# A change to a kernel

A Trainium2 kernel in Tile. Each change is traced through the code before it is run; then its result is given, and at the end why.

## The inputs

From the reference program:

~~~python
kernel_name = 'mk_conv_attn_hybrid_d4_conv_nchw256_086e31'
~~~

The reference program's inputs, by name, type and shape:

~~~text
x: float32 [8, 256, 32, 32]
L0_conv_norm1_w: float32 [256]
L0_conv_norm1_b: float32 [256]
L0_conv_norm2_w: float32 [256]
L0_conv_norm2_b: float32 [256]
L0_conv_gamma1: float32 [256, 1, 1]
L0_conv_gamma2: float32 [256, 1, 1]
L0_conv_qkv_w: float32 [512, 256]
L0_conv_qkv_g: float32 [512]
L0_conv_qkv_b: float32 [512]
L0_conv_qkv_m: float32 [512]
L0_conv_qkv_v: float32 [512]
L0_conv_pe_w: float32 [256, 1, 3, 3]
L0_conv_pe_g: float32 [256]
L0_conv_pe_b: float32 [256]
L0_conv_pe_m: float32 [256]
L0_conv_pe_v: float32 [256]
L0_conv_proj_w: float32 [256, 256]
L0_conv_proj_g: float32 [256]
L0_conv_proj_b: float32 [256]
L0_conv_proj_m: float32 [256]
L0_conv_proj_v: float32 [256]
L0_conv_pi_w: float32 [1024, 256]
L0_conv_dw_w: float32 [1024, 1, 3, 3]
L0_conv_fft_p: float32 [256, 1, 1, 8, 5]
L0_conv_po_w: float32 [256, 512]
L1_conv_w1: float32 [64, 256]
L1_conv_g1: float32 [64]
L1_conv_b1: float32 [64]
L1_conv_w_off: float32 [18, 64, 3, 3]
L1_conv_w_def: float32 [64, 64, 3, 3]
L1_conv_w3: float32 [256, 64]
L1_conv_g3: float32 [256]
L1_conv_b3: float32 [256]
L2_attn_Wq: float32 [256, 256]
L2_attn_bq: float32 [256]
L2_attn_Wk: float32 [256, 256]
L2_attn_bk: float32 [256]
L2_attn_Wv: float32 [256, 256]
L2_attn_bv: float32 [256]
L2_attn_W1: float32 [256, 256]
L2_attn_b1: float32 [256]
L2_attn_W2: float32 [256, 256]
L2_attn_b2: float32 [256]
L2_attn_g_ln: float32 [256]
L2_attn_beta_ln: float32 [256]
L2_attn_g_lnff: float32 [256]
L2_attn_beta_lnff: float32 [256]
L2_ffn_attention_mask: float32 [8, 1, 1, 4096]
L2_ffn_wr: float32 [256, 1]
L2_ffn_br: float32 [1]
L2_ffn_w1: float32 [256, 1024]
L2_ffn_b1: float32 [1024]
L2_ffn_w2: float32 [1024, 256]
L2_ffn_b2: float32 [256]
L3_attn_qkv_w: float32 [768, 256]
L3_attn_qkv_b: float32 [768]
L3_attn_proj_w: float32 [256, 256]
L3_attn_proj_b: float32 [256]
L3_ffn_router_w: float32 [8, 256]
L3_ffn_w1: float32 [8, 256, 256]
L3_ffn_b1: float32 [8, 256]
L3_ffn_w2: float32 [8, 256, 256]
L3_ffn_b2: float32 [8, 256]
~~~

## The kernel

This version passes the check below. Parts that the changes do not touch are left out, as marked.

~~~python
from contextlib import ExitStack
import numpy as np
import concourse.bass as bass
import concourse.tile as tile
from concourse import mybir
from concourse._compat import with_exitstack
from concourse.masks import make_causal_mask, make_identity, make_lower_triangular
F32 = mybir.dt.float32
I32 = mybir.dt.int32
AF = mybir.ActivationFunctionType
ALU = mybir.AluOpType
AX = mybir.AxisListType
PSUM = bass.MemoryType.PSUM
P = 128
B = 8
C = 256
KC = C // P
N = 1024
HF = 512
IMG = 32
# ... lines 21 to 29 stand in the diff
        self.psC = ctx.enter_context(tc.tile_pool(name="psC", bufs=1, space=PSUM))
# ... lines 31 to 39 stand in the diff
        nc.gpsimd.memset(self.ones, 1.0 / C)
        self.eps5 = self.constant(1e-5, "eps5")
        self.eps6 = self.constant(1e-6, "eps6")
    def constant(self, value, name):
        t = self.const.tile([P, 1], F32, name=name)
        self.nc.gpsimd.memset(t, value)
        return t
    def bankA(self, name="pa"):
        return self.psA.tile([P, N], F32, tag="A", name=name)
    def bankB(self, name="pb"):
        return self.psB.tile([P, HF], F32, tag="B", name=name)
    def bankC(self, name="pc"):
        return self.psC.tile([P, N], F32, tag="C", name=name)
    def load(self, pool, name, rearr=None, eng=None, **kw):
        src = self.dram[name]
        if rearr:
            src = src.rearrange(rearr, **kw)
        t = pool.tile(list(src.shape), F32, tag=f"w_{name}", name=f"w_{name}")
        (eng or self.nc.sync).dma_start(out=t, in_=src)
        return t
    def linear(self, ps, w, src, m, cols, k=KC):
        for i in range(k):
            self.nc.tensor.matmul(
                ps, lhsT=w[:, i, m], rhs=src[:, i, cols], start=(i == 0), stop=(i == k - 1)
            )
    def channel_mean(self, src):
        ps = self.bankB("stat")
        for k in range(KC):
            self.nc.tensor.matmul(
                ps, lhsT=self.ones, rhs=src[:, k, :], start=(k == 0), stop=(k == KC - 1)
            )
        return ps
    def rsqrt(self, out, in_, eps):
        self.nc.scalar.activation(out, in_, AF.Ln, bias=eps)
        self.nc.scalar.activation(out, out, AF.Exp, scale=-0.5)
    def layer_norm(self, dst, src, tmp, eps, affine=None):
        nc = self.nc
        for h in range(N // HF):
            cols = bass.ts(h, HF)
            mean = self.channel_mean(src[:, :, cols])
            xc = tmp.tile([P, KC, HF], F32, tag="ln_xc", name="ln_xc")
            for k in range(KC):
                nc.vector.tensor_tensor(xc[:, k, :], src[:, k, cols], mean, ALU.subtract)
            nc.scalar.activation(dst[:, :, cols], xc, AF.Square)
            var = self.channel_mean(dst[:, :, cols])
            r = tmp.tile([P, HF], F32, tag="ln_r", name="ln_r")
            self.rsqrt(r, var, eps)
            for k in range(KC):
                if affine is None:
                    nc.gpsimd.tensor_tensor(dst[:, k, cols], xc[:, k, :], r, ALU.mult)
                else:
                    g, b = affine
                    nc.vector.scalar_tensor_tensor(
                        dst[:, k, cols], xc[:, k, :], g(k), r, ALU.mult, ALU.mult
                    )
                    nc.gpsimd.tensor_scalar(
                        dst[:, k, cols], dst[:, k, cols], b(k), None, ALU.add
                    )
    def rms_norm(self, dst, src, tmp, w, b, eps):
        nc = self.nc
        for h in range(N // HF):
            cols = bass.ts(h, HF)
            nc.scalar.activation(dst[:, :, cols], src[:, :, cols], AF.Square)
            ms = self.channel_mean(dst[:, :, cols])
            r = tmp.tile([P, HF], F32, tag="ln_r", name="ln_r")
            self.rsqrt(r, ms, eps)
            for k in range(KC):
                nc.vector.scalar_tensor_tensor(
                    dst[:, k, cols], src[:, k, cols], w(k), r, ALU.mult, ALU.mult
                )
                nc.gpsimd.tensor_scalar(dst[:, k, cols], dst[:, k, cols], b(k), None, ALU.add)
def img(ap):
    return ap.rearrange("p (h w) -> p h w", w=IMG)
def depthwise(nc, out, src, taps, bias=None):
    for t in range(9):
        win = src[:, t // 3 : t // 3 + IMG, t % 3 : t % 3 + IMG]
        if t == 0:
            nc.scalar.activation(
                out, win, AF.Identity, scale=taps(t), bias=0.0 if bias is None else bias
            )
        else:
            nc.vector.scalar_tensor_tensor(out, win, taps(t), out, ALU.mult, ALU.add)
def layer0(net):
    tc, nc = net.tc, net.nc
    NH = 4
    SCALE = 32 ** (-0.5)
    with ExitStack() as ctx:
        wp = ctx.enter_context(tc.tile_pool(name="l0w", bufs=1))
        vec = net.load(wp, "l0_vec")
        nb = 10
        g, bb, m, v = (vec[:, i * nb : (i + 1) * nb] for i in range(4))
        o0 = 4 * nb
        n1w, n1b, n2w, n2b, gm1, gm2 = (
            (lambda k, i=i: vec[:, o0 + 2 * i + k : o0 + 2 * i + k + 1]) for i in range(6)
        )
        pe_taps = vec[:, o0 + 12 : o0 + 30].rearrange("p (k t) -> p k t", t=9)
        dw_taps = vec[:, o0 + 30 : o0 + 102].rearrange("p (k t) -> p k t", t=9)
        wq = net.load(wp, "l0_wq", "(k p) o -> p k o", p=P)
        wkk = net.load(wp, "l0_wk", "(k p) o -> p k o", p=P)
        wv = net.load(wp, "l0_wv", "(k p) o -> p k o", p=P)
        wproj = net.load(wp, "l0_wproj", "(k p) o -> p k o", p=P)
        wpi = net.load(wp, "l0_wpi", "(k p) o -> p k o", p=P, eng=nc.scalar)
        wpo = net.load(wp, "l0_wpo", "(k p) o -> p k o", p=P, eng=nc.scalar)
        fwd = net.load(wp, "l0_fwd", eng=nc.scalar)
        inv = net.load(wp, "l0_inv", eng=nc.scalar)
        with tc.tile_pool(name="l0i", bufs=1) as ini:
            fsel = net.load(ini, "l0_fsel")
            fftp = net.load(ini, "l0_fftp")
            gam2 = net.load(ini, "l0_gam2")
            st = wp.tile([P, 2 * nb], F32, name="bn_st")
            s, t = st[:, :nb], st[:, nb:]
            net.rsqrt(s, v, net.eps5)
            nc.vector.tensor_tensor(s, s, g, ALU.mult)
# ... lines 153 to 157 left out
            pw = wp.tile([P, KC, 9], F32, name="pe_w")
            for k in range(KC):
                nc.vector.tensor_scalar(pw[:, k, :], pe_taps[:, k, :], s[:, 6 + k : 7 + k], None, ALU.mult)
            gain = wp.tile([P, C], F32, name="gain")
# ... lines 162 to 164 left out
        wk = ctx.enter_context(tc.tile_pool(name="l0", bufs=1))
        dbl = ctx.enter_context(tc.tile_pool(name="l0d", bufs=2))
        def sc(i):
            return s[:, i : i + 1]
        def sh(i):
            return t[:, i : i + 1]
        vpad = wk.tile([P, KC, PAD, PAD], F32, name="vpad")
        nc.gpsimd.memset(vpad.rearrange("p k h w -> p (k h w)"), 0.0)
        va = wk.tile([P, N // P, 6, 64], F32, name="va")
        nc.gpsimd.memset(va.rearrange("p t h d -> p (t h d)"), 1.0)
        hpads = [wk.tile([P, PAD, PAD], F32, tag=f"hpad{i}", name=f"hpad{i}") for i in range(2)]
        for hp in hpads:
            nc.gpsimd.memset(hp.rearrange("p h w -> p (h w)"), 0.0)
        def attention(b):
            x = net.x[b]
            xn = wk.tile([P, KC, N], F32, tag="xn", name="xn")
# ... lines 181 to 184 left out
            for i, (w, dst) in enumerate(((wq, q), (wkk, k), (wv, None))):
                for c in range(KC):
# ... lines 187 to 190 left out
                    if dst is None:
                        nc.vector.tensor_scalar(o[:, c, :], ps, sc(j), sh(j), ALU.mult, ALU.add)
                        nc.scalar.activation(
                            vpad[:, c, 1 : 1 + IMG, 1 : 1 + IMG], img(ps), AF.Identity,
                            scale=sc(j), bias=sh(j),
# ... lines 196 to 235 left out
            for h in range(NH):
# ... lines 237 to 256 left out
                rr = wk.tile([P, N], F32, tag="rr", name="rr")
# ... lines 258 to 269 left out
        def ffn(b):
            x = net.x[b]
            xn = wk.tile([P, KC, N], F32, tag="xn2", name="xn2")
            net.rms_norm(xn, x, dbl, n2w, n2b, net.eps6)
            hg = wk.tile([P, 4, 4, 2, P], F32, tag="hg", name="hg")
            for i in range(4):
                accs = []
                for j, c in enumerate((i, 4 + i)):
                    hp = hpads[j]
# ... lines 279 to 286 left out
                for pc in range(2):
                    a0, a1 = (
# ... lines 289 to 294 left out
            for pr in range(4):
                for pc in range(2):
# ... lines 297 to 314 left out
                    for c in range(KC):
                        xt = img(x[:, c, :])[:, tok[0], tok[1]]
# ... lines 317 to 322 left out
def layer1(net):
    tc, nc = net.tc, net.nc
    D = 64
    nc.scalar.preload_act_table_set("natural_log_exp_and_others")
    with ExitStack() as ctx:
        wp = ctx.enter_context(tc.tile_pool(name="l1w", bufs=1))
        wk = ctx.enter_context(tc.tile_pool(name="l1", bufs=1))
        dbl = ctx.enter_context(tc.tile_pool(name="l1d", bufs=2))
        tri = ctx.enter_context(tc.tile_pool(name="l1t", bufs=3))
        vec = net.load(wp, "l1_vec")
# ... lines 333 to 346 left out
        def group_norm(ps, n, gsel, g, b):
            st = dbl.tile([P, 2, 6], F32, tag="gn_st", name="gn_st")
# ... lines 349 to 366 left out
        def sample(b):
# ... lines 368 to 371 left out
            scale, shift = group_norm(ps, D, gsel1, col(0, D), col(1, D))
# ... lines 373 to 377 left out
            for h in range(2):
                po = net.bankB("off")
                for t in range(9):
                    dy, dx = t // 3, t % 3
# ... lines 382 to 418 left out
            for h in range(2):
                cols = bass.ts(h, HF)
                nc.vector.tensor_tensor(s[:, cols], acc[h * D : (h + 1) * D, :HF], xd[:, cols], ALU.add)
            for k in range(KC):
# ... lines 423 to 428 left out
                scale, shift = group_norm(ps, P, gsel3, col(2 + k), col(4 + k))
# ... lines 430 to 434 left out
def layer2_attention(net):
    tc, nc = net.tc, net.nc
    NT = N // P
    nc.scalar.preload_act_table_set("natural_log_exp_and_others")
    with ExitStack() as ctx:
        wp = ctx.enter_context(tc.tile_pool(name="l2w", bufs=1))
        wk = ctx.enter_context(tc.tile_pool(name="l2", bufs=1))
        dbl = ctx.enter_context(tc.tile_pool(name="l2d", bufs=2))
        vec = net.load(wp, "l2_vec")
        wq, wkk, wv = (net.load(wp, f"l2_w{n}", "(k p) o -> p k o", p=P) for n in "qkv")
# ... lines 445 to 454 left out
        after = wp.tile([P, NT, NT], F32, name="after")
# ... lines 456 to 464 left out
        def sample(b):
            x = net.x[b]
            xn = wk.tile([P, KC, N], F32, tag="xn", name="xn")
# ... lines 468 to 486 left out
            pr = wk.tile([P, off[NT]], F32, tag="pr", name="pr")
            nm = dbl.tile([P, NT], F32, tag="nm", name="nm")
            sums = dbl.tile([P, NT], F32, tag="sums", name="sums")
            for i in range(NT):
# ... lines 491 to 502 left out
                nc.scalar.activation(
                    pr[:, off[i] : off[i + 1]], ps[:, :n], AF.Exp, scale=1.0 / 16, bias=m,
                    accum_out=sums[:, i : i + 1],
# ... lines 506 to 521 left out
            for g in range(2):
# ... lines 523 to 539 left out
                cols = bass.ts(g, HF)
# ... lines 541 to 564 left out
def layer2_ffn(net):
    tc, nc = net.tc, net.nc
    NT = N // P
    H = 1024
    PICKED = N // 2 - 1
    with ExitStack() as ctx:
        wp = ctx.enter_context(tc.tile_pool(name="l2fw", bufs=1))
        dbl = ctx.enter_context(tc.tile_pool(name="l2fd", bufs=2))
        vec = net.load(wp, "l2f_vec")
# ... lines 574 to 578 left out
        def sample(b):
            x = net.x[b]
            xn = dbl.tile([P, KC, N], F32, tag="xn", name="xn")
# ... lines 582 to 594 left out
            cnt = dbl.tile([P, 3, NT], F32, tag="cnt", name="cnt")
            nc.vector.memset(cnt[:, 1, 0:1], 0.0)
            junk = dbl.tile([P, N], F32, tag="junk", name="junk")
            for t in range(NT):
                w = wcol[:, t : t + 1]
                nc.vector.tensor_scalar(junk, wrow, w, None, ALU.is_gt, ALU.add, accum_out=cnt[:, 0, t : t + 1])
                if t:
                    nc.vector.tensor_scalar(
                        junk[:, : t * P], wrow[:, : t * P], w, None, ALU.is_equal, ALU.add,
                        accum_out=cnt[:, 1, t : t + 1],
                    )
                nc.vector.scalar_tensor_tensor(
                    junk[:, :P], wrow[:, bass.ts(t, P)], w, earlier, ALU.is_equal, ALU.mult,
                    accum_out=cnt[:, 2, t : t + 1],
# ... lines 609 to 621 left out
            for h in range(2):
                cols = bass.ts(h, HF)
# ... lines 624 to 636 left out
def layer3_attention(net):
    tc, nc = net.tc, net.nc
    NT = N // P
    SCALE = 32 ** (-0.5)
    nc.scalar.preload_act_table_set("natural_log_exp_and_others")
    with ExitStack() as ctx:
        wp = ctx.enter_context(tc.tile_pool(name="l3w", bufs=1))
        wk = ctx.enter_context(tc.tile_pool(name="l3", bufs=1))
        dbl = ctx.enter_context(tc.tile_pool(name="l3d", bufs=2))
        tri = ctx.enter_context(tc.tile_pool(name="l3t", bufs=4))
        vec = net.load(wp, "l3_vec")
        wq, wkk, wv = (net.load(wp, f"l3_w{n}", "(k p) o -> p k o", p=P) for n in "qkv")
# ... lines 649 to 653 left out
        vas = [wk.tile([P, NT, 4, 3, 32], F32, tag=f"va{i}", name=f"va{i}") for i in range(2)]
        for va in vas:
            nc.gpsimd.memset(va.rearrange("p t g j d -> p (t g j d)"), 1.0)
        def sample(b):
            x = net.x[b]
            xn = wk.tile([P, KC, N], F32, tag="xn", name="xn")
# ... lines 660 to 668 left out
            va = vas[b % 2]
# ... lines 670 to 676 left out
            for g in range(4):
                acc = net.bankC("av")
                for kt in range(NT):
                    for j in range(2):
# ... lines 681 to 683 left out
                        for hh in range(2):
                            nc.tensor.matmul(
                                ps[:, bass.ts(hh, HF)],
                                lhsT=k[r : r + 32, c, bass.ts(kt, P)],
# ... lines 688 to 691 left out
                        nc.scalar.activation(e, ps, AF.Square, scale=SCALE, bias=five)
                        lhsT = va[:, kt, g].rearrange("p j d -> p (j d)")[:, 32 * j : 32 * j + 64]
                        for hh in range(2):
                            nc.tensor.matmul(
                                acc[64 * j : 64 * j + 64, bass.ts(hh, HF)], lhsT=lhsT, rhs=e[:, bass.ts(hh, HF)],
                                start=(kt == 0), stop=(kt == NT - 1),
                            )
                for j in range(2):
                    h = 2 * g + j
                    c, r = h // 4, 32 * (h % 4)
                    me = slice(r, r + 32)
                    num = acc[96 * j : 96 * j + 32]
                    den = acc[32 + 32 * j : 64 + 32 * j]
                    rr = wk.tile([P, N], F32, tag="rr", name="rr")
                    nc.scalar.activation(rr[me], den, AF.Ln)
                    nc.scalar.activation(rr[me], rr[me], AF.Exp, scale=-1.0)
                    nc.vector.tensor_tensor(o[me, c, :], num, rr[me], ALU.mult)
            for c in range(KC):
                nc.gpsimd.tensor_scalar(o[:, c, :], o[:, c, :], bv(c), None, ALU.add)
            for c in range(KC):
                for h in range(2):
                    cols = bass.ts(h, HF)
                    ps = net.bankB("proj")
                    net.linear(ps, wo, o, bass.ts(c, P), cols)
                    nc.vector.scalar_tensor_tensor(x[:, c, cols], ps, bo(c), x[:, c, cols], ALU.add, ALU.add)
        for b in range(B):
            sample(b)
def layer3_experts(net):
    tc, nc = net.tc, net.nc
    NT = N // P
    E = 8
    with ExitStack() as ctx:
        wp = ctx.enter_context(tc.tile_pool(name="l3fw", bufs=1))
        dbl = ctx.enter_context(tc.tile_pool(name="l3fd", bufs=2))
        vec = net.load(wp, "l3f_vec")
        wr = net.load(wp, "l3f_wr", "(k p) o -> p k o", p=P)
        sel = net.load(wp, "l3f_sel")
        before = net.load(wp, "l3f_before")
        b2 = net.load(wp, "l3f_b2")
        w1 = net.load(wp, "l3f_w1", "e (k p) o -> p e k o", p=P)
        w2 = net.load(wp, "l3f_w2", "e (k p) o -> p e k o", p=P, eng=nc.scalar)
        before = before.rearrange("p (e f) -> p e f", f=E)
        def sample(b):
            x = net.x[b]
            xn = dbl.tile([P, KC, N], F32, tag="xn", name="xn")
            net.layer_norm(xn, x, dbl, net.eps5)
            for c in range(KC):
                nc.gpsimd.tensor_tensor(x[:, c, :], x[:, c, :], xn[:, c, :], ALU.add)
            ps = net.bankB("lg")
            for t in range(NT):
                net.linear(ps[:, bass.ts(t, E)], xn, wr, bass.ts(t, P), slice(0, E))
            pr = dbl.tile([P, NT, E], F32, tag="pr", name="pr")
            nc.vector.tensor_copy(pr, ps[:, : NT * E].rearrange("p (t e) -> p t e", e=E))
            red = dbl.tile([P, NT], F32, tag="red", name="red")
            def each(v):
                return v.unsqueeze(2).to_broadcast([P, NT, E])
            nc.vector.tensor_reduce(red, pr, AX.X, ALU.max)
            nc.vector.tensor_tensor(pr, pr, each(red), ALU.subtract)
            nc.scalar.activation(pr, pr, AF.Exp)
            nc.vector.tensor_reduce(red, pr, AX.X, ALU.add)
            nc.vector.reciprocal(red, red)
            nc.vector.tensor_tensor(pr, pr, each(red), ALU.mult)
            mine = pr.unsqueeze(3).to_broadcast([P, NT, E, E])
            other = pr.unsqueeze(2).to_broadcast([P, NT, E, E])
            gt = dbl.tile([P, NT, E, E], F32, tag="gt", name="gt")
            eq = dbl.tile([P, NT, E, E], F32, tag="eq", name="eq")
            nc.vector.tensor_tensor(gt, other, mine, ALU.is_gt)
            nc.vector.tensor_tensor(eq, other, mine, ALU.is_equal)
            nc.vector.tensor_tensor(eq, eq, before.unsqueeze(1).to_broadcast([P, NT, E, E]), ALU.mult)
            nc.vector.tensor_tensor(gt, gt, eq, ALU.add)
            rank = dbl.tile([P, NT, E], F32, tag="rank", name="rank")
            nc.vector.tensor_reduce(rank, gt, AX.X, ALU.add)
            nc.vector.scalar_tensor_tensor(rank, rank, 1.5, pr, ALU.is_lt, ALU.mult)
            nc.vector.tensor_reduce(red, rank, AX.X, ALU.add)
            nc.vector.tensor_scalar(red, red, 1e-12, None, ALU.max)
            nc.vector.reciprocal(red, red)
            nc.vector.tensor_tensor(rank, rank, each(red), ALU.mult)
            ps = net.bankA("cT")
            for t in range(NT):
                nc.tensor.transpose(ps[:E, bass.ts(t, P)], rank[:, t, :], net.ident)
            cT = dbl.tile([E, N], F32, tag="cT", name="cT")
            nc.vector.tensor_copy(cT, ps[:E])
            for h in range(2):
                cols = bass.ts(h, HF)
                acc = net.bankC("moe")
                for c in range(KC):
                    nc.tensor.matmul(
                        acc[:, bass.ts(c, HF)], lhsT=b2[:, bass.ts(c, P)], rhs=cT[:, cols], start=True, stop=False
                    )
                for e in range(E):
                    pc = net.bankB("ce")
                    nc.tensor.matmul(pc, lhsT=sel[:, e, :], rhs=cT[:, cols], start=True, stop=True)
                    ph = net.bankA("h")
                    hs = dbl.tile([P, KC, HF], F32, tag="hs", name="hs")
                    for m in range(KC):
                        pm = ph[:, bass.ts(m, HF)]
                        net.linear(pm, w1[:, e], xn, bass.ts(m, P), cols)
                        nc.scalar.activation(hs[:, m, :], pm, AF.Gelu, bias=vec[:, 2 * e + m : 2 * e + m + 1])
                        nc.vector.tensor_tensor(hs[:, m, :], hs[:, m, :], pc, ALU.mult)
                    for c in range(KC):
                        for m in range(KC):
                            nc.tensor.matmul(
                                acc[:, bass.ts(c, HF)], lhsT=w2[:, e, m, bass.ts(c, P)], rhs=hs[:, m, :],
                                start=False, stop=(e == E - 1 and m == KC - 1),
                            )
                for c in range(KC):
# ... lines 798 to 808 stand in the diff
def _cols(v):
    v = np.asarray(v).reshape(-1)
    return np.ascontiguousarray(v.reshape(-1, P).T)
def _fourier():
    a = np.arange(8)
    basis, sel = [], []
    for v in range(5):
        for u in range(8):
            if v in (0, 4) and u > 4:
                continue
            row = np.zeros(40)
            if v in (0, 4):
                row[u * 5 + v] += 0.5
                row[(-u) % 8 * 5 + v] += 0.5
            else:
                row[u * 5 + v] = 1.0
            ph = 2 * np.pi * (u * a[:, None] + v * a[None, :]) / 8
            if v in (0, 4) and u in (0, 4):
                basis.append(np.cos(ph) / 8)
                sel.append(row)
            else:
                basis += [np.cos(ph) * np.sqrt(2) / 8, np.sin(ph) * np.sqrt(2) / 8]
                sel += [row, row]
    basis, sel = np.array(basis), np.array(sel)
    f = np.zeros((8, 2, 8, 2, 64))
    for p in range(2):
        f[:, p, :, p, :] = basis.transpose(1, 2, 0)
    f = f.reshape(P, P)
    return f.astype(np.float32), f.T.copy().astype(np.float32), np.tile(sel, (2, 1)).T.copy().astype(np.float32)
def pack(i):
    d = {"x": i["x"].reshape(B, C, N)}
    z = {k[8:]: v for k, v in i.items() if k.startswith("L0_conv_")}
    heads = np.arange(512).reshape(4, 128)
    v_rows = heads[:, 64:].reshape(-1)
    def padded(a, lo, fill, at32=None):
        a = a[heads[:, lo : lo + 32]]
        o = np.full((4, 64) + a.shape[2:], fill, a.dtype)
        o[:, :32] = a
        if at32 is not None:
            o[:, 32] = at32
        return o.reshape((256,) + a.shape[2:])
    for n, lo in (("q", 0), ("k", 32)):
        d[f"l0_w{n}"] = np.ascontiguousarray(padded(z["qkv_w"], lo, 0).T)
    d["l0_wv"] = np.ascontiguousarray(z["qkv_w"][v_rows].T)
    d["l0_wproj"] = np.ascontiguousarray(z["proj_w"].T)
    d["l0_wpi"] = np.ascontiguousarray(z["pi_w"].T)
    d["l0_wpo"] = np.ascontiguousarray(z["po_w"].T)
    cols = []
    for n, fill in (("g", 0), ("b", 0), ("m", 0), ("v", 1)):
        a = z[f"qkv_{n}"]
        cols += [
            _cols(padded(a, 0, fill)),
            _cols(padded(a, 32, fill, 1 if n == "b" else None)),
            _cols(a[v_rows]), _cols(z[f"pe_{n}"]), _cols(z[f"proj_{n}"]),
        ]
    cols += [_cols(z[n]) for n in ("norm1_w", "norm1_b", "norm2_w", "norm2_b", "gamma1", "gamma2")]
    cols.append(z["pe_w"].reshape(KC, P, 9).transpose(1, 0, 2).reshape(P, -1))
    cols.append(z["dw_w"].reshape(8, P, 9).transpose(1, 0, 2).reshape(P, -1))
    d["l0_vec"] = np.concatenate(cols, 1)
    d["l0_fwd"], d["l0_inv"], d["l0_fsel"] = _fourier()
    d["l0_fftp"] = np.ascontiguousarray(z["fft_p"].reshape(C, 40).T)
    d["l0_gam2"] = np.tile(z["gamma2"].reshape(1, C), (P, 1))
    z = {k[8:]: v for k, v in i.items() if k.startswith("L1_conv_")}
    d["l1_w1"] = z["w1"].T
    d["l1_woff"] = z["w_off"].reshape(18, 64, 9).transpose(1, 2, 0)
    d["l1_wdef"] = z["w_def"].reshape(64, 64, 9).transpose(1, 2, 0)
    d["l1_w3"] = z["w3"].T
    p = np.arange(P)
    d["l1_vec"] = np.concatenate(
        [np.tile(z[n].reshape(64, 1), (2, 1)) for n in ("g1", "b1")]
        + [_cols(z[n]) for n in ("g3", "b3")]
        + [-(p % IMG).astype(np.float32)[:, None]]
        + [-(4 * c + p // IMG).astype(np.float32)[:, None] for c in range(8)], 1
    )
    d["l1_gsel1"] = np.kron(np.eye(32), np.full((2, 2), 0.5)).astype(np.float32)
    d["l1_gsel3"] = np.kron(np.eye(16), np.full((8, 8), 0.125)).astype(np.float32)
    tap, yy, xx = np.meshgrid(np.arange(9), np.arange(IMG), np.arange(IMG), indexing="ij")
    d["l1_base"] = np.stack([yy + tap // 3 - 1, xx + tap % 3 - 1], 1).reshape(18, N).astype(np.float32)
    d["l1_sel"] = np.repeat(np.eye(18, dtype=np.float32)[:, :, None], P, 2)
    z = {k[8:]: v for k, v in i.items() if k.startswith("L2_attn_")}
    for n, w in (("q", "Wq"), ("k", "Wk"), ("v", "Wv"), ("1", "W1"), ("2", "W2")):
        d[f"l2_w{n}"] = z[w].T
    d["l2_vec"] = np.concatenate(
        [_cols(z[n]) for n in ("bq", "bk", "bv", "b1", "b2", "g_ln", "beta_ln", "g_lnff", "beta_lnff")], 1
    )
    z = {k[7:]: v for k, v in i.items() if k.startswith("L2_ffn_")}
    d["l2f_wr"] = np.tile(z["wr"], (1, P))
    d["l2f_w1"], d["l2f_w2"] = z["w1"], z["w2"]
    d["l2f_vec"] = np.concatenate([_cols(z["b1"]), _cols(z["b2"]), np.tile(z["br"].reshape(1, 1), (P, 1))], 1)
    z = {k[8:]: v for k, v in i.items() if k.startswith("L3_attn_")}
    for j, n in enumerate("qkv"):
        d[f"l3_w{n}"] = z["qkv_w"][j * C : (j + 1) * C].T
    d["l3_wo"] = z["proj_w"].T
    d["l3_vec"] = np.concatenate([_cols(z["qkv_b"]), _cols(z["proj_b"])], 1)
    z = {k[7:]: v for k, v in i.items() if k.startswith("L3_ffn_")}
    d["l3f_wr"] = z["router_w"].T
    d["l3f_w1"], d["l3f_w2"], d["l3f_b2"] = z["w1"], z["w2"], z["b2"]
# ... lines 906 to 911 stand in the diff
    from concourse.bass_utils import run_bass_kernel_spmd as _run
    nc = _bacc.Bacc("TRN2", target_bir_lowering=False, num_devices=1)
    arrays = {f"in_{k}_dram": v for k, v in pack({k: np.asarray(v) for k, v in inputs.items()}).items()}
    dram = {
        k[3:-5]: nc.dram_tensor(k, v.shape, mybir.dt.from_np(v.dtype), kind="ExternalInput").ap()
        for k, v in arrays.items()
    }
    out = nc.dram_tensor("out_0_dram", (B, C, N), F32, kind="ExternalOutput").ap()
    with tile.TileContext(nc) as tc:
        network(tc, dram, out)
    r = _run(nc, [arrays], core_ids=[0])
    return r.results[0]["out_0_dram"].reshape(B, C, IMG, IMG)
~~~

## The check

Each version is built for the chip and then run in the instruction-level simulator with its race detector on. The run must end, and the outputs must be finite and agree with the reference within bounds. A version can fail by a data race, a semaphore race, a deadlock, NaN or inf, wrong values, a read of memory that it has not written, or a refusal by the build. The simulator fills memory that was never written with NaN and refuses most reads of bytes that still belong to an earlier tile. Tile gives a tile its slot at its first write; tiles of one tag take their slots in the order in which the code first writes them, while other ready work may be reordered; a deadlock over slots is found when the kernel is built.

## Change 1, to the kernel above

~~~diff
--- before.py
+++ after.py
@@ -21,9 +21,10 @@
 PAD = IMG + 2
 FILL = -2.0**15 + 1.0
 class Net:
-    def __init__(self, ctx, tc, dram, out):
+    def __init__(self, ctx, tc, dram, out, src=None):
         self.tc, self.nc, self.dram, self.out = tc, tc.nc, dram, out
         nc = self.nc
+        src = src or [dram["x"][b].rearrange("(k p) n -> p k n", p=P) for b in range(B)]
         self.const = ctx.enter_context(tc.tile_pool(name="const", bufs=1))
         xpool = ctx.enter_context(tc.tile_pool(name="x", bufs=1))
         self.psA = ctx.enter_context(tc.tile_pool(name="psA", bufs=2, space=PSUM))
@@ -31,9 +32,7 @@
         self.psB = ctx.enter_context(tc.tile_pool(name="psB", bufs=2, space=PSUM))
         self.x = [xpool.tile([P, KC, N], F32, tag=f"x{b}", name=f"x{b}") for b in range(B)]
         for b in range(B):
-            nc.sync.dma_start(
-                out=self.x[b], in_=dram["x"][b].rearrange("(k p) n -> p k n", p=P)
-            )
+            nc.sync.dma_start(out=self.x[b], in_=src[b])
         self.ident = self.const.tile([P, P], F32, name="ident")
         make_identity(nc, self.ident)
         self.ones = self.const.tile([P, P], F32, name="ones")
@@ -798,11 +797,368 @@
                     nc.vector.tensor_tensor(x[:, c, cols], acc[:, bass.ts(c, HF)], x[:, c, cols], ALU.add)
         for b in range(B):
             sample(b)
-LAYERS = [layer0, layer1, layer2_attention, layer2_ffn, layer3_attention, layer3_experts]
+class Fast:
+    def __init__(self, ctx, tc, dram, out):
+        self.tc, self.nc, self.dram, self.out = tc, tc.nc, dram, out
+        nc = self.nc
+        self.const = ctx.enter_context(tc.tile_pool(name="const", bufs=1))
+        self.dpool = ctx.enter_context(tc.tile_pool(name="acts", bufs=1, space=bass.MemoryType.DRAM))
+        self.ident = self.const.tile([P, P], F32, name="ident")
+        make_identity(nc, self.ident)
+        self.unit = self.const.tile([P, P], F32, name="unit")
+        nc.gpsimd.memset(self.unit, 1.0)
+        self.mean64 = self.const.tile([P, 64], F32, name="mean64")
+        nc.gpsimd.memset(self.mean64, 1.0 / C)
+        self.eps5 = self.constant(1e-5, "eps5")
+        self.eps6 = self.constant(1e-6, "eps6")
+        self.sums = self.dpool.tile([P, 256], F32, name="sums0")
+        self.src = [dram["x"][b].rearrange("(k p) n -> p k n", p=P) for b in range(B)]
+        self.stage = 0
+    def constant(self, value, name):
+        t = self.const.tile([P, 1], F32, name=name)
+        self.nc.gpsimd.memset(t, value)
+        return t
+    load = Net.load
+    linear = Net.linear
+    rsqrt = Net.rsqrt
+    def next_buffers(self, last):
+        self.stage += 1
+        if last:
+            return [self.out[b].rearrange("(k p) n -> p k n", p=P) for b in range(B)]
+        return [
+            self.dpool.tile([P, KC, N], F32, tag=f"d{self.stage}_{b}", name=f"d{self.stage}_{b}")
+            for b in range(B)
+        ]
+    def pinned(self, *ins):
+        for i in ins:
+            self.tc.keep_in_program_order(i)
+def spread(main, others):
+    (gen, n), rest = main, [[g, m, 0] for g, m in others]
+    for i in range(n):
+        for r in rest:
+            while r[2] < r[1] and r[2] * n <= i * r[1]:
+                next(r[0], None)
+                r[2] += 1
+        next(gen, None)
+    for g in [gen] + [r[0] for r in rest]:
+        for _ in g:
+            pass
+def fast0(net, dst):
+    tc, nc = net.tc, net.nc
+    NH, KD = 4, 32
+    SCALE = KD ** (-0.5)
+    QG = 256
+    NT = N // P
+    with ExitStack() as ctx:
+        wp = ctx.enter_context(tc.tile_pool(name="f0w", bufs=1))
+        one = ctx.enter_context(tc.tile_pool(name="f0a", bufs=1))
+        two = ctx.enter_context(tc.tile_pool(name="f0b", bufs=2))
+        three = ctx.enter_context(tc.tile_pool(name="f0c", bufs=3))
+        four = ctx.enter_context(tc.tile_pool(name="f0d", bufs=4))
+        psS = ctx.enter_context(tc.tile_pool(name="f0s", bufs=1, space=PSUM))
+        psM = ctx.enter_context(tc.tile_pool(name="f0m", bufs=2, space=PSUM))
+        nc.scalar.preload_act_table_set("natural_log_exp_and_others")
+        vec = net.load(wp, "f0_vec")
+        nb = 8
+        g, bb, m, v = (vec[:, i * nb : (i + 1) * nb] for i in range(4))
+        n1w, n1b, n2w, n2b, gm1 = (
+            (lambda k, i=i: vec[:, 4 * nb + 2 * i + k : 4 * nb + 2 * i + k + 1]) for i in range(5)
+        )
+        o0 = 4 * nb + 10
+        pe_taps = vec[:, o0 : o0 + 18].rearrange("p (k t) -> p k t", t=9)
+        dw_taps = vec[:, o0 + 18 : o0 + 90].rearrange("p (k t) -> p k t", t=9)
+        wqk = net.load(wp, "f0_wqk", "(k p) o -> p k o", p=P)
+        wv = net.load(wp, "f0_wv", "(k p) o -> p k o", p=P)
+        wproj = net.load(wp, "f0_wproj", "(k p) o -> p k o", p=P)
+        wpi = net.load(wp, "l0_wpi", "(k p) o -> p k o", p=P, eng=nc.scalar)
+        wpo = net.load(wp, "l0_wpo", "(k p) o -> p k o", p=P, eng=nc.scalar)
+        fwd = net.load(wp, "l0_fwd", eng=nc.scalar)
+        inv = net.load(wp, "l0_inv", eng=nc.scalar)
+        st = wp.tile([P, 2 * nb], F32, name="bn_st")
+        s, t = st[:, :nb], st[:, nb:]
+        pw = wp.tile([P, KC, 9], F32, name="pe_w")
+        pib = wp.tile([P, 8], F32, name="pib")
+        gain = wp.tile([P, C], F32, name="gain")
+        def bank(name):
+            return psM.tile([P, HF], F32, tag="m", name=name)
+        with tc.tile_pool(name="f0i", bufs=1) as ini:
+            fsel = net.load(ini, "l0_fsel")
+            fftp = net.load(ini, "l0_fftp")
+            gam2 = net.load(ini, "l0_gam2")
+            net.rsqrt(s, v, net.eps5)
+            nc.vector.tensor_tensor(s, s, g, ALU.mult)
+            nc.vector.tensor_tensor(t, m, s, ALU.mult)
+            nc.vector.tensor_tensor(t, bb, t, ALU.subtract)
+            ps = bank("nb")
+            for j in range(4):
+                w = wqk[:, :, bass.ts(j, P)] if j < 2 else wv[:, :, bass.ts(j - 2, P)]
+                for k in range(KC):
+                    nc.tensor.matmul(ps[:, j : j + 1], lhsT=w[:, k, :], rhs=n1b(k), start=(k == 0), stop=(k == KC - 1))
+            for j in range(8):
+                for k in range(KC):
+                    nc.tensor.matmul(
+                        ps[:, 4 + j : 5 + j], lhsT=wpi[:, k, bass.ts(j, P)], rhs=n2b(k),
+                        start=(k == 0), stop=(k == KC - 1),
+                    )
+            nbt = ini.tile([P, 4], F32, name="nbt")
+            nc.vector.tensor_tensor(nbt, ps[:, :4], s[:, :4], ALU.mult)
+            nc.vector.tensor_tensor(t[:, :4], t[:, :4], nbt, ALU.add)
+            nc.vector.tensor_copy(pib, ps[:, 4:12])
+            for w, n in ((wqk, n1w), (wv, n1w), (wpi, n2w)):
+                for k in range(KC):
+                    nc.vector.tensor_scalar(w[:, k, :], w[:, k, :], n(k), None, ALU.mult)
+            for k in range(KC):
+                nc.vector.tensor_tensor(s[:, 6 + k : 7 + k], s[:, 6 + k : 7 + k], gm1(k), ALU.mult)
+                nc.vector.tensor_tensor(t[:, 6 + k : 7 + k], t[:, 6 + k : 7 + k], gm1(k), ALU.mult)
+                dg = ini.tile([P, P], F32, tag=f"dg{k}", name=f"dg{k}")
+                nc.vector.tensor_scalar(dg, net.ident, s[:, 6 + k : 7 + k], None, ALU.mult)
+                ps = bank("row")
+                nc.tensor.matmul(ps[:, :P], lhsT=net.unit, rhs=dg, start=True, stop=True)
+                for i in range(KC):
+                    nc.vector.tensor_tensor(
+                        wproj[:, i, bass.ts(k, P)], wproj[:, i, bass.ts(k, P)], ps[:, :P], ALU.mult
+                    )
+            for k in range(KC):
+                nc.vector.tensor_scalar(pw[:, k, :], pe_taps[:, k, :], s[:, 4 + k : 5 + k], None, ALU.mult)
+            ps = bank("gain")
+            nc.tensor.matmul(ps[:, :C], lhsT=fsel, rhs=fftp, start=True, stop=True)
+            nc.vector.tensor_tensor(gain, ps[:, :C], gam2, ALU.mult)
+        S = psS.tile([P, NH, 2, QG], F32, tag="S", name="S")
+        A = psS.tile([P, KC, QG], F32, tag="A", name="A")
+        D = psS.tile([P, 2, QG], F32, tag="D", name="D")
+        xs, qs, ks, vas, os, pes = ({} for _ in range(6))
+        def sc(i):
+            return s[:, i : i + 1]
+        def sh(i):
+            return t[:, i : i + 1]
+        def normed(b):
+            x = xs[b]
+            xn = one.tile([P, KC, N], F32, tag="xn", name="xn")
+            nc.scalar.activation(xn, x, AF.Square)
+            ps = bank("ms")
+            for k in range(KC):
+                for h in range(2):
+                    nc.tensor.matmul(
+                        ps[64 * h : 64 * h + 64], lhsT=net.mean64, rhs=xn[:, k, bass.ts(h, HF)],
+                        start=(k == 0), stop=(k == KC - 1),
+                    )
+            r = two.tile([P, HF], F32, tag="r", name="r")
+            net.rsqrt(r, ps, net.eps6)
+            for h in range(2):
+                pr = bank("rb")
+                nc.tensor.matmul(
+                    pr, lhsT=net.unit[64 * h : 64 * h + 1, :], rhs=r[64 * h : 64 * h + 1, :], start=True, stop=True
+                )
+                cols = bass.ts(h, HF)
+                nc.vector.tensor_tensor(
+                    xn[:, :, cols], x[:, :, cols], pr.unsqueeze(1).to_broadcast([P, KC, HF]), ALU.mult
+                )
+            return xn
+        def depthwise(out, src, taps, bias=None):
+            nc.scalar.activation(out, src, AF.Identity, scale=taps(4), bias=0.0 if bias is None else bias)
+            for t_ in (0, 1, 2, 3, 5, 6, 7, 8):
+                dy, dx = t_ // 3 - 1, t_ % 3 - 1
+                to, fr = (
+                    v_[:, max(0, -s_ * dy) : IMG - max(0, s_ * dy), max(0, -s_ * dx) : IMG - max(0, s_ * dx)]
+                    for v_, s_ in ((out, 1), (src, -1))
+                )
+                nc.vector.scalar_tensor_tensor(to, fr, taps(t_), to, ALU.mult, ALU.add)
+        def before_attention(b):
+            x = xs[b] = three.tile([P, KC, N], F32, tag="x", name="x")
+            nc.sync.dma_start(out=x, in_=net.src[b])
+            yield
+            xn = normed(b)
+            yield
+            v = one.tile([P, KC, N], F32, tag="v", name="v")
+            for c in range(KC):
+                for h in range(2):
+                    ps = bank("v")
+                    net.linear(ps, wv, xn, bass.ts(c, P), bass.ts(h, HF))
+                    nc.scalar.activation(
+                        v[:, c, bass.ts(h, HF)], ps, AF.Identity, scale=sc(2 + c), bias=sh(2 + c)
+                    )
+                    yield
+            for d, (j, name) in ((qs, (0, "q")), (ks, (1, "k"))):
+                d[b] = two.tile([P, N], F32, tag=name, name=name)
+                for h in range(2):
+                    ps = bank("qk")
+                    net.linear(ps, wqk, xn, bass.ts(j, P), bass.ts(h, HF))
+                    nc.scalar.activation(d[b][:, bass.ts(h, HF)], ps, AF.Identity, scale=sc(j), bias=sh(j))
+                    yield
+            va = vas[b] = two.tile([P, NT, KC, P], F32, tag="va", name="va")
+            for t2 in range(0, NT, 2):
+                ps = bank("vT")
+                for i in range(2):
+                    for c in range(KC):
+                        nc.tensor.transpose(ps[:, bass.ts(2 * i + c, P)], v[:, c, bass.ts(t2 + i, P)], net.ident)
+                nc.scalar.copy(va[:, t2 : t2 + 2].rearrange("p t c d -> p (t c d)"), ps)
+                yield
+            pe = pes[b] = one.tile([P, KC, N], F32, tag="pe", name="pe")
+            for c in range(KC):
+                depthwise(img(pe[:, c, :]), img(v[:, c, :]), lambda t_, c=c: pw[:, c, t_ : t_ + 1], sh(4 + c))
+                yield
+        def attention(b):
+            q, k, va = qs[b], ks[b], vas[b]
+            o = os[b] = one.tile([P, KC, N], F32, tag="o", name="o")
+            steps = [(gq, kt) for gq in range(N // QG) for kt in range(NT)]
+            es = {}
+            def values(i):
+                gq, kt = steps[i]
+                e = es.pop(i)
+                first, last = kt == 0, kt == NT - 1
+                for fresh, lhs, out in (
+                    (True, lambda h: net.unit[:, 0:32], lambda h: D[32 * h : 32 * h + 32, gq % 2, :]),
+                    (True, lambda h: va[:, kt, 0, 32 * h : 32 * h + 32], lambda h: A[32 * h : 32 * h + 32, 0, :]),
+                    (False, lambda h: va[:, kt, 1, 32 * h : 32 * h + 32], lambda h: A[32 * h : 32 * h + 32, 1, :]),
+                ):
+                    for h in range(NH):
+                        nc.tensor.matmul(
+                            out(h), lhsT=lhs(h), rhs=e[:, h, :], start=first and fresh, stop=last,
+                            skip_group_check=True,
+                        )
+                if last:
+                    finish(gq)
+            def finish(gq):
+                cols = bass.ts(gq, QG)
+                d = two.tile([P, QG], F32, tag="d", name="d")
+                nc.scalar.copy(d, D[:, gq % 2, :])
+                nc.sync.dma_start(
+                    out=net.sums[16 * b + 4 * gq : 16 * b + 4 * gq + 4, :], in_=d[0:P:32, :]
+                )
+                rr = two.tile([P, QG], F32, tag="rr", name="rr")
+                nc.scalar.activation(rr, d, AF.Ln)
+                nc.scalar.activation(rr, rr, AF.Exp, scale=-1.0)
+                nc.vector.tensor_tensor(
+                    o[:, :, cols], A, rr.unsqueeze(1).to_broadcast([P, KC, QG]), ALU.mult
+                )
+                nc.gpsimd.tensor_tensor(o[:, :, cols], o[:, :, cols], pes[b][:, :, cols], ALU.add)
+                if gq % 2:
+                    h = gq // 2
+                    x = xs[b]
+                    for c in range(KC):
+                        ps = bank("proj")
+                        net.linear(ps, wproj, o, bass.ts(c, P), bass.ts(h, HF))
+                        xc = x[:, c, bass.ts(h, HF)]
+                        nc.vector.scalar_tensor_tensor(xc, ps, sh(6 + c), xc, ALU.add, ALU.add)
+            for i, (gq, kt) in enumerate(steps):
+                for h in range(NH):
+                    nc.tensor.matmul(
+                        S[:, h, i % 2, :], lhsT=k[32 * h : 32 * h + 32, bass.ts(kt, P)],
+                        rhs=q[32 * h : 32 * h + 32, bass.ts(gq, QG)], start=True, stop=True,
+                    )
+                e = es[i] = three.tile([P, NH, QG], F32, tag="e", name="e")
+                nc.scalar.activation(e, S[:, :, i % 2, :], AF.Exp, scale=SCALE)
+                if i:
+                    values(i - 1)
+                yield
+            values(len(steps) - 1)
+            yield
+        def ffn(b):
+            x = xs[b]
+            xn = normed(b)
+            yield
+            hg = one.tile([P, 4, 4, 2, P], F32, tag="hg", name="hg")
+            def patches(a, pc):
+                return a.rearrange("p (pr r w) -> p pr r w", r=8, w=IMG)[:, :, :, 16 * pc : 16 * pc + 16]
+            def paired(i, pc):
+                return hg[:, i, :, pc, :].rearrange("p pr (r w) -> p pr r w", w=16)
+            a1 = {}
+            for i in range(8):
+                hp = three.tile([P, N], F32, tag="hp", name="hp")
+                for h in range(2):
+                    ps = bank("pi")
+                    net.linear(ps, wpi, xn, bass.ts(i, P), bass.ts(h, HF))
+                    nc.scalar.activation(hp[:, bass.ts(h, HF)], ps, AF.Identity, bias=pib[:, i : i + 1])
+                a = a1[i] = (four if i < 4 else two).tile([P, N], F32, tag="a1" if i < 4 else "a2", name="a")
+                depthwise(img(a), img(hp), lambda t_, i=i: dw_taps[:, i, t_ : t_ + 1])
+                if i == 3:
+                    for j in range(4):
+                        for pc in range(2):
+                            net.pinned(nc.scalar.activation(paired(j, pc), patches(a1[j], pc), AF.Gelu))
+                    net.pinned(nc.scalar.preload_act_table_set("natural_log_exp_and_others"))
+                if i >= 4:
+                    for pc in range(2):
+                        w = paired(i - 4, pc)
+                        nc.gpsimd.tensor_tensor(w, w, patches(a, pc), ALU.mult)
+                yield
+            for pr in range(4):
+                for pc in range(2):
+                    rows, wide = slice(8 * pr, 8 * pr + 8), slice(16 * pc, 16 * pc + 16)
+                    ps = bank("po")
+                    for k in range(4):
+                        nc.tensor.matmul(
+                            ps[:, :C], lhsT=hg[:, k, pr, pc, :], rhs=wpo[:, k, :],
+                            start=(k == 0), stop=(k == 3),
+                        )
+                    u = two.tile([P, C], F32, tag="u", name="u")
+                    nc.scalar.copy(u, ps[:, :C])
+                    ps = bank("fft")
+                    nc.tensor.matmul(ps[:, :C], lhsT=fwd, rhs=u, start=True, stop=True)
+                    f = two.tile([P, C], F32, tag="f", name="f")
+                    nc.vector.tensor_tensor(f, ps[:, :C], gain, ALU.mult)
+                    for c in range(KC):
+                        nc.tensor.matmul(
+                            ps[:, C + c * P : C + (c + 1) * P], lhsT=f[:, bass.ts(c, P)], rhs=inv, start=True, stop=True
+                        )
+                    xt = x.rearrange("p k (h w) -> p k h w", w=IMG)[:, :, rows, wide]
+                    nc.vector.tensor_tensor(
+                        xt, ps[:, C:].rearrange("p (k h w) -> p k h w", k=KC, w=16), xt, ALU.add
+                    )
+                    yield
+            nc.sync.dma_start(out=dst[b], in_=x)
+            yield
+        NB, NA, NF = 16, 33, 18
+        for _ in before_attention(0):
+            pass
+        for b in range(B):
+            others = []
+            if b:
+                others.append((ffn(b - 1), NF))
+            if b + 1 < B:
+                others.append((before_attention(b + 1), NB))
+            spread((attention(b), NA), others)
+        for _ in ffn(B - 1):
+            pass
+GENERAL = [layer0, layer1, layer2_attention, layer2_ffn, layer3_attention, layer3_experts]
+LAYERS = [fast0, layer1, layer2_attention, layer2_ffn, layer3_attention, layer3_experts]
+LEAST, MOST = 1e-25, 1e30
+def beyond(fast, flag):
+    nc, tc = fast.nc, fast.tc
+    with tc.tile_pool(name="bey", bufs=1) as pool, tc.tile_pool(name="beyp", bufs=1, space=PSUM) as pp:
+        t = pool.tile([P, 256], F32, name="bey_t")
+        nc.sync.dma_start(out=t, in_=fast.sums)
+        junk = pool.tile([P, 256], F32, name="bey_j")
+        cnt = pool.tile([P, 2], F32, name="bey_c")
+        nc.vector.tensor_scalar(junk, t, LEAST, None, ALU.is_ge, ALU.add, accum_out=cnt[:, 0:1])
+        nc.vector.tensor_scalar(junk, t, MOST, None, ALU.is_le, ALU.add, accum_out=cnt[:, 1:2])
+        nc.vector.tensor_tensor(cnt[:, 0:1], cnt[:, 0:1], cnt[:, 1:2], ALU.add)
+        nc.vector.tensor_scalar(cnt[:, 0:1], cnt[:, 0:1], 511.5, None, ALU.is_lt)
+        ps = pp.tile([P, 1], F32, name="bey_p")
+        nc.tensor.matmul(ps, lhsT=fast.unit, rhs=cnt[:, 0:1], start=True, stop=True)
+        nc.vector.tensor_scalar(flag, ps, 0.5, None, ALU.is_gt)
 @with_exitstack
-def network(ctx: ExitStack, tc: tile.TileContext, dram, out, layers=None):
-    net = Net(ctx, tc, dram, out)
-    for layer in layers or LAYERS:
+def network(ctx: ExitStack, tc: tile.TileContext, dram, out, layers=None, whole=True):
+    flag = ctx.enter_context(tc.tile_pool(name="flag", bufs=1)).tile([P, 1], I32, name="flag")
+    layers = layers or LAYERS
+    quick = [f for f in layers if f.__name__.startswith("fast")]
+    with ExitStack() as inner:
+        fast = Fast(inner, tc, dram, out)
+        for f in quick:
+            dst = fast.next_buffers(f is layers[-1])
+            f(fast, dst)
+            fast.src = dst
+        if whole:
+            beyond(fast, flag)
+        if len(quick) < len(layers):
+            with ExitStack() as rest:
+                general(rest, tc, dram, out, layers[len(quick):], fast.src)
+    if whole:
+        again = tc.nc.values_load(flag[0:1, 0:1])
+        with tc.If(again > 0), ExitStack() as inner:
+            general(inner, tc, dram, out, GENERAL)
+def general(ctx, tc, dram, out, layers, src=None):
+    net = Net(ctx, tc, dram, out, src)
+    for layer in layers:
         layer(net)
     for b in range(B):
         net.nc.sync.dma_start(out=out[b].rearrange("(k p) n -> p k n", p=P), in_=net.x[b])
@@ -906,6 +1262,22 @@
     d["l3f_vec"] = _cols(z["b1"])
     d["l3f_sel"] = np.repeat(np.eye(8, dtype=np.float32)[:, :, None], P, 2)
     d["l3f_before"] = np.tile(np.tril(np.ones((8, 8), np.float32), -1).reshape(1, 64), (P, 1))
+    z = {k[8:]: v for k, v in i.items() if k.startswith("L0_conv_")}
+    heads = np.arange(512).reshape(4, 128)
+    q_rows, k_rows = heads[:, :32].reshape(-1), heads[:, 32:64].reshape(-1)
+    v_of = (64 * np.arange(4)[None, :, None] + 32 * np.arange(2)[:, None, None] + np.arange(32)).reshape(-1)
+    v_rows = heads[:, 64:].reshape(-1)[v_of]
+    d["f0_wqk"] = z["qkv_w"][np.concatenate([q_rows, k_rows])].T
+    d["f0_wv"] = z["qkv_w"][v_rows].T
+    d["f0_wproj"] = z["proj_w"].T[v_of]
+    cols = []
+    for n in "gbmv":
+        a = z[f"qkv_{n}"]
+        cols += [_cols(a[q_rows]), _cols(a[k_rows]), _cols(a[v_rows]), _cols(z[f"pe_{n}"][v_of]), _cols(z[f"proj_{n}"])]
+    cols += [_cols(z[n]) for n in ("norm1_w", "norm1_b", "norm2_w", "norm2_b", "gamma1")]
+    cols.append(z["pe_w"][v_of].reshape(KC, P, 9).transpose(1, 0, 2).reshape(P, -1))
+    cols.append(z["dw_w"].reshape(8, P, 9).transpose(1, 0, 2).reshape(P, -1))
+    d["f0_vec"] = np.concatenate(cols, 1)
     return {k: np.ascontiguousarray(v) for k, v in d.items()}
 def kernel(**inputs):
     import concourse.bacc as _bacc
~~~

### Trace

1. The diff, in order.
 - `Net.__init__` takes `src`; its x loads read `src[b]`.
 - `Fast` adds a const pool, a DRAM pool "acts", `sums` [128,256], and `pinned`.
 - `spread` interleaves generators.
 - `fast0` replaces layer0 on the main path. Pools: `one` (1 buffer: xn, v, pe, o, hg), `two` (r, q, k, va, d, rr, a2, u, f), `three` (x, e, hp), `four` (a1). PSUM: `psS` (S, A, D) and `psM` (tag "m", 2 buffers).
 - `beyond` sets a flag from `sums`; `network` runs the old path under `tc.If`.
 - `pack` adds f0_wqk, f0_wv, f0_wproj, f0_vec.

2. `src` in `Net`. The fast path passes eight DRAM tiles from `next_buffers`. Each is written by `nc.sync.dma_start(out=dst[b], in_=x)` at the end of `ffn(b)`, for b 0 to 7, before `Net` reads it. In the `If` branch `src` is None, so the input is used. Every element has a writer.

3. PSUM in `fast0`. S holds 4*2*256*4 = 8192 bytes, four banks; A holds 2048, D holds 2048; tag "m" has two banks of 2048. The sum is eight banks. `beyp` opens after `fast0` has closed its pools, and `Net` opens its banks after `beyp` closes. This fits.

4. Does the accumulation in A lose a partial sum? At kt=0, c=0 uses `start=first and fresh`, which is True, and c=1 uses False. The Trainium skill's PSUM page says that a starting matmul clears the bits of the whole bank on the quadrants it writes, and a later one overwrites where the bit is clear. For quadrant h, c=0 clears and c=1 then overwrites its own columns; kt=1..7 adds to both. D's start clears the bits of its finished other half, but not that half's data. A and D hold the right sums.

5. Row tiles in S. `S[:, h, i % 2, :]` gives each h its own 2 KiB bank, and k and q start at partition 32h. Four row tiles thus write four banks, as the PSUM page demands. For `normed`, h=0 writes partitions 0 to 63 and h=1 writes 64 to 127 of one bank; these are separate quadrants, so the interleaved starts do not clear each other.

6. SBUF estimate in `fast0`: `one` 8+8+8+8+16 = 48 KiB; `two` 2*26 = 52 KiB; `three` 3*16 = 48 KiB; `four` 16 KiB; weights about 21 KiB; `ini` below 5 KiB; const about 1.3 KiB. The total is near 191 KiB, far enough below about 208 KiB.

7. New names in `pack`. f0_vec has 4*8 + 10 + 18 + 72 = 132 columns; the code cuts 32, then five pairs, then 18 at o0=42, then 72 ending at 132. The order q, k, v(2), pe(2), proj(2) matches `sc(0)`, `sc(1)`, `sc(2 + c)`, `s[4+k]`, `s[6+k]`. Indices agree.

8. `spread`, by hand. Yields: `before_attention` 1+1+4+4+4+2 = 16 = NB; `attention` 32+1 = 33 = NA; `ffn` 1+8+8+1 = 18 = NF. The test is `r[2] * n <= i * r[1]` with n=33. Step j of `ffn` runs at the first i with 33j <= 18i: j=0 at i=0, j=1 at 2, j=2 at 4, j=3 at 6, j=8 at 15. Step j of `before_attention` runs at the first i with 33j <= 16i: j=0 at 0, j=1 at 3, j=2 at 5, j=15 at 31.

9. Rotation of x, three buffers. At b=2, x3 needs the slot of x0, whose last reader is the store in `ffn(0)`. That ran within the spread of b=1, wholly earlier in the code. x2 and x1 hold the other slots. This closes on `three.tile([P, KC, N], F32, tag="x"`.

10. Question: can the tag "xn", one buffer, serve both side generators? Both call `normed`, which does `xn = one.tile([P, KC, N], F32, tag="xn", name="xn")`.
 - b=0: only `before_attention(1)` is beside attention. Its xn follows that of `before_attention(0)`, already fully traced. No trouble.
 - b=1: the others are `ffn(0)` and `before_attention(2)`. At i=0, `ffn(0)` step 0 makes xn (call it F) and scales it. At i=2, step 1 runs `net.linear(ps, wpi, xn, ...)` for channel 0. At i=3, `before_attention(2)` step 1 calls `normed(2)`, whose `nc.scalar.activation(xn, x, AF.Square)` is the first write of a new xn (call it G). F is still read by channels 1 to 7, at i=4 through 15.
 G therefore cannot get its slot until the pi matmuls of channel 7 are done.

11. That alone would only be a wait, since other ready work may be moved ahead. Can the pi matmuls of channels 1 to 7 move ahead? They write `bank("pi")`, tag "m" of `psM`. Between them in the code stands `ps = bank("ms")` of `normed(2)`, at i=3. Its first write is the matmul with `rhs=xn[:, k, bass.ts(h, HF)]`, which reads G. Tiles of one tag are first written in the code's order, so the "pi" banks of channel 1 come after "ms". The chain is:
 - Square into G waits for F's release;
 - F's release waits for pi matmuls of channels 1 to 7;
 - those wait their turn in tag "m" behind "ms";
 - "ms" waits for the Square into G.
 This is a closed cycle. Two buffers of "m" do not help, because the order of first writes, not the number of free banks, blocks it.

12. Can anything undo the cycle? The two `rb` banks of `normed(2)` also follow "ms" and also read G's normalisation. `pinned` only orders the Gelu work of channels 0 to 3 and the table preload behind it, which stand at i=8. The rounding in `spread` does not move the step: j=1 of `before_attention` needs 33 <= 16i, hence i=3, against 33*2 <= 18i, hence i=4, for channel 1 of `ffn`. The cycle is present in every one of b=1 to 6.

13. Remaining places. `pe` has one buffer: pe(b+1) is written at i=29 and 31, while `finish(3)` reads pe(b) after i=32. That finish needs only "proj" banks and no bank stands behind pe(b+1), so that is a wait, not a cycle. `hg` is written and consumed inside one `ffn`. In `beyond`, `sums` rows 16b+4gq to +3 cover 0 to 127, so all 128 rows have writers. The definition of `keep_in_program_order` is not printed; nothing rests on it here. Operands: A, the ps banks and `pr` are the only PSUM inputs of their Vector instructions, and GpSimd touches SBUF only.

14. Weighing. Accumulation, banks, space and data layout close. The fault met is the slot cycle between tags "xn" and "m" at b=1, i=3 and 4; it does not depend on timing, and stands before any value is computed. The forecast is a deadlock over slots, found when the kernel is built.

Verdict before the run: it deadlocks (chance of passing: 6 in 100).

### Result

The version deadlocked.

~~~text
DeadlockException: Deadlock detected!
Tile x_2058 (needed by I-2059, InstDMACopy from kernel.py::968) is waiting for a slot of tag 'x' (without tag= or offset=, a tile's tag is its name) of pool 'f0c' (bufs=3); all of that tag's slots are held by x_1037, x_202, x_299.
Tile xn_1102 (needed by I-1103, InstActivation from kernel.py::937) is waiting for a slot of tag 'xn' (without tag= or offset=, a tile's tag is its name) of pool 'f0a' (bufs=1); all of that tag's slots are held by xn_1021.
If the tiles on a line above must be live at the same time, raise bufs= for their tag or give some of them another tag.
  line 1292, in kernel: with tile.TileContext(nc) as tc:
~~~

## Trying a fix

Steps 10 and 11 found this. xn_1102 is G, needed by the Square I-1103; xn_1021 is F, holding the one slot of tag 'xn' in pool f0a. x_2058 is x3, stuck behind unfinished ffn(0). The repair is to supply a second xn slot.

~~~diff
--- before.py
+++ after.py
@@ -934,5 +934,5 @@
         def normed(b):
             x = xs[b]
-            xn = one.tile([P, KC, N], F32, tag="xn", name="xn")
+            xn = two.tile([P, KC, N], F32, tag="xn", name="xn")
             nc.scalar.activation(xn, x, AF.Square)
             ps = bank("ms")
~~~

G now takes the slot of an older, finished xn, so "ms" no longer waits for F; in each later spread the two generators alternate, and each xn follows one wholly read earlier in the code. Only pe(b+1) still precedes its predecessor's last reader, with no bank behind it. Space rises by 8 KiB to about 199 KiB, below about 208. Values and races after the build remain the main risk. Chance of passing: 83 in 100.

The patched version passed the check.

The pass confirms that a second xn slot is enough and that SBUF and PSUM fit; it does not measure the forecast's 199 KiB, and the patched version was not run on a chip. "with no bank behind it" is inexact: banks of tag "m", "proj" among them, follow pe(b+1) in the code, but none up to the last read of pe(b) waits for pe(b+1). The patch cures the fault, adding no order and giving up 8 KiB; separate tags in the two callers of `normed` would also serve.

## Why change 1 failed

The rule that decides the case is the check's: Tile gives a slot at the first write, and tiles of one tag are first written in code order. A one-slot tag is therefore safe only if nothing that its holder's last reader needs has to wait for that tag's next first write. Before the change, x was loaded at the start and each sample's attention or ffn stood whole in the code, so no second xn stood between one xn and its readers.

On a chip. The build stops while the instructions are being ordered, so no program exists and nothing reaches a chip.

The trace in hindsight. The forecast was right, and steps 10 and 11 decided it. The message confirms the "xn" half, one tile waiting on another for the single slot. The "m" half comes from the code, since no line of the message names that tag; the pass with a second xn slot and an unchanged "m" agrees with it. Step 13's "after i=32" is loose, since `finish(3)` runs at i=32, which changes nothing. Its "no bank stands behind pe(b+1)" is inexact too: banks stand behind it in the code, but none up to the last read of pe(b) waits for it. The pass bears out its reading of `pe` as a wait. Step 9 rightly has x3 wait for the store in `ffn(0)`; in the failure that store is never reached, hence the line on tag 'x'. Step 12's further trips, b=2 to 6, were not shown by the failing build.

To carry over. When a change interleaves two generators, check each tag that both take, in a shared helper or elsewhere, and whose slots can all be held when its next tile comes: if every holder of those slots still needs a slot of another shared tag whose order places it behind one that the later caller can write only once it holds the first tag's slot, the two tags form a cycle, however many buffers the second has.
